# A change to a kernel

A Trainium2 kernel in raw Bass. Each change is traced through the code before it is run; then its result is given, and at the end why.

## The inputs

The reference program's inputs, by name, type and shape:

~~~text
x: float32 [32, 128, 128]
cond_1024: float32 [32, 128]
ctx_1024: float32 [32, 77, 128]
L0_xcond_W_mod: float32 [128, 768]
L0_xcond_b_mod: float32 [768]
L0_xcond_W_qkv: float32 [128, 384]
L0_xcond_b_qkv: float32 [384]
L0_xcond_W_proj: float32 [128, 128]
L0_xcond_b_proj: float32 [128]
L0_xcond_W_qc: float32 [128, 128]
L0_xcond_b_qc: float32 [128]
L0_xcond_W_kvc: float32 [128, 256]
L0_xcond_b_kvc: float32 [256]
L0_xcond_W_cproj: float32 [128, 128]
L0_xcond_b_cproj: float32 [128]
L0_xcond_W_mlp1: float32 [128, 512]
L0_xcond_b_mlp1: float32 [512]
L0_xcond_W_mlp2: float32 [512, 128]
L0_xcond_b_mlp2: float32 [128]
~~~

## The kernel

This version passes the check below. Parts that the changes do not touch are left out, as marked.

~~~python
from contextlib import ExitStack
import concourse.bass as bass
from concourse import mybir
B, T, C = 32, 128, 128
H, D = 16, 8
S = 77
F = 512
G = 2
NPAIR = B // G
GT, GS = G * T, G * S
NF = F // 128
MG = 4
NGRP = B // MG
NU = 4
BEATS = 2 * NU
# ... lines 16 to 18 left out
SCALE = float(D) ** -0.5
# ... lines 20 to 23 left out
HALF = 64
# ... lines 25 to 27 left out
def self_max(t):
    return ("here", t) if t < NU else None
def cross_max(t):
    return ("back2", t - NU) if t >= NU else None
def cross_exp(t):
    return ("back3", t - 1) if 1 <= t <= NU else None
def self_exp(t):
    return ("here", t - NU - 1) if t > NU else ("back1", NU - 1) if t == 0 else None
def cross_pv(t):
    return ("back3", t - 2) if 2 <= t <= NU + 1 else None
def self_pv(t):
    return ("here", t - NU - 2) if t > NU + 1 else ("back1", NU - 2 + t) if t <= 1 else None
# ... lines 40 to 43 left out
MISC = [("max_c1", "back3", 0), ("proj_c", "back4", 1),
# ... lines 45 to 60 left out
    def first(self, m=1):
        return isinstance(self.n, int) and self.n < m
# ... lines 63 to 66 left out
class Slot:
# ... lines 68 to 82 left out
    def use_before(self, uses, stream, u):
        at = next(n for n, (name, _, unit) in enumerate(uses) if (name, unit) == (stream, u))
        slot = self
        for _ in range(3 * len(uses)):
            at -= 1
            if at < 0:
                slot, at = slot.before(), at + len(uses)
            name, whose, unit = uses[at]
# ... lines 91 to 93 left out
    def job_before(self, name):
        names = [m[0] for m in MISC]
        slot, at = self, names.index("x1_t" if name == "x_t" else name)
        for _ in range(4 * len(MISC)):
            at -= 1
            if at < 0:
                slot, at = slot.before(), len(MISC) - 1
            job, whose, bank = MISC[at]
# ... lines 102 to 107 left out
def slots(engine, emit, between=None):
# ... lines 109 to 117 left out
def block_kernel(nc, x, cond, ctx, w_mod, b_mod, w_qkv, b_qkv, w_proj, b_proj, w_qc, b_qc, w_kvc, b_kvc,
                 w_cproj, b_cproj, w_mlp1, b_mlp1, w_mlp2, b_mlp2, out):
# ... lines 120 to 122 left out
    with es:
        def sb(name, shape, dt=f32):
            return es.enter_context(nc.sbuf_tensor(name, shape, dt))
        def pairbuf(name, shape, dt=f32):
            return [sb(f"{name}{i}", shape, dt) for i in range(2)]
        sems = {}
# ... lines 129 to 136 left out
        wproj_sb = sb("wproj_sb", [C, C])
        wqc_sb = sb("wqc_sb", [C, C])
        wkvc_sb = sb("wkvc_sb", [C, 2 * C])
        wcproj_sb = sb("wcproj_sb", [C, C])
# ... lines 141 to 144 left out
        bdh = sb("bdh", [C, 4])
        bv_sb = sb("bv_sb", [C, 2])
        bo_sb = sb("bo_sb", [C, 3])
        b1_sb = sb("b1_sb", [128, NF])
        bo2 = sb("bo2", [C, 2])
# ... lines 150 to 163 left out
        for kind, rows in (("x", T), ("ctx", S), ("x1", T)):
            ln[kind] = dict(rows=rows, stats=sb(f"{kind}_stats", [rows, G, 6]), mv=sb(f"{kind}_mv", [rows, G, 2]),
                            ve=sb(f"{kind}_ve", [rows, G]), rstd=sb(f"{kind}_rstd", [rows, G]),
                            xn=sb(f"{kind}_n", [rows, G, C]))
# ... lines 168 to 187 left out
        for kind in ("s", "c"):
            att[kind] = dict(sum=sb(f"{kind}_sum", [128, G, 2, T]),
                             rden=sb(f"{kind}_rden", [T, 2 * G, 8]),
                             o=sb(f"{kind}_o", [T, 2 * G, 8, D]))
# ... lines 192 to 212 left out
        wide = [es.enter_context(nc.psum_tensor(f"wide{i}", [128, 2, 512], f32)) for i in range(2)]
        ps_max, ps_st = wide
        ps_o = es.enter_context(nc.psum_tensor("ps_o", [128, 512], f32))
        ps_misc = [es.enter_context(nc.psum_tensor(f"ps_misc{i}", [128, 512], f32)) for i in range(3)]
        ps_nt, ps_yt = ps_misc[2], ps_misc[0]
        def y_bank(g):
            return ps_misc[2] if isinstance(g, int) and g == 0 else ps_o
        def h_bank(g, k):
            return wide[1 - k // 2 if isinstance(g, int) and g == 0 else k // 2][:, k % 2]
        for name in ("cond_in w_in wm_in wq_in bm_in bd_in b_in bc_in b1_in w12_in wc_in x_in0 x_in1 x_in2 x_in3 x_in4 c_in0 c_in1 c_in2 c_in3 c_in4 z_pool z_dve zq_set zk_set zv_set zvc_set "
                     "pad_set id_set wdh_set wdc_set cond_t condT_set "
                     "tanh_set silu_set mod_ps mod_set bo_ps bo_set gb_set gsrc_set g3_set k0_set g_ps g_set sel_set "
# ... lines 225 to 260 left out
        def bass_view(vt, keys):
            return bass.AP(vt, 0, [[G * H * 32, keys], [64, G * NM], [32 + 2 * D, 2], [1, D]])
        key_parts = [qkcp[:, 1, n].rearrange("c (b k) -> c b k", b=G)[:, :, 0:S] for n in range(3)]
        u32 = mybir.dt.uint32
        def stack(queue, dst, parts, name, chosen):
            for a, b in chosen:
                c = COMBOS.index((a, b))
                queue.dma_start(dst[c:128:ROWSTEP], parts[:].rearrange("c a p t -> c (a p) t")[:, a:b + 4:b + 3 - a]
                                ).then_inc(sems[name], 16)
        block = es.enter_context(nc.Block())
        @block.sync
        def _(sp):
            def o_rows(src):
                return src.rearrange("(j r m) c -> r j m c", r=2, m=2 * D)
            def halves(n, src, at, name):
                for s_ in range(2):
                    sp.dma_start(bdh[HALF * s_:HALF * (s_ + 1), n:n + 1],
                                 src[at:at + C].rearrange("(m s d o) -> s d m o", s=2, d=D, o=1)[s_]
                                 ).then_inc(sems[name], 16)
            def load_x(n):
                lo, hi = PIECES[n:n + 2]
                sp.dma_start(xs[:, lo:hi], x[lo:hi].rearrange("b t c -> t b c")).then_inc(sems[f"x_in{n}"], 16)
            def load_c(n):
                lo, hi = PIECES[n:n + 2]
                sp.dma_start(ctx_sb[:, lo:hi], ctx[lo:hi].rearrange("b t c -> t b c")).then_inc(sems[f"c_in{n}"], 16)
            sp.dma_start(cond_sb[:], cond).then_inc(sems["cond_in"], 16)
            sp.dma_start(wmod_sb[:], w_mod).then_inc(sems["wm_in"], 16)
# ... lines 288 to 293 stand in the diff
                sp.dma_start(dst[:], src).then_inc(sems["wc_in"], 16)
            load_c(0)
            with nc.allow_non_contiguous_dma(reason="bias columns"):
# ... lines 297 to 309 stand in the diff
                                 src[r * H:(r + 1) * H, b]).then_inc(sems[name], 16)
            def slot(s):
                a, h, f, e = (s.pair(n) for n in ("ahead", "here", "back2", "back3"))
                if f:
                    if f.first(2):
                        w(sp, "zq_set", 4)
                        w(sp, "zk_set", 4)
                    hold(sp, "kc2_set", f.n + 1)
                    hold(sp, "qch_set", f.n + 1)
                    if not f.first(2):
                        w(sp, "stc_ps", 2 * NU * (f.n - 1))
                    stack(sp, qkc_st[f.par], qkcp, f"qkc_in{f.par}", CROSS_ORDER[0])
                if e:
                    w(sp, "nmcT_set", 2 * e.n + 2)
                    max_rows(qkc_st[e.par], 1, nmcT, f"mc_in{e.par}1")
                if f:
                    w(sp, "qc1_set", f.n + 1)
                    stack(sp, qkc_st[f.par], qkcp, f"qkc_in{f.par}", CROSS_ORDER[1])
                    w(sp, "qc2_set", f.n + 1)
                    stack(sp, qkc_st[f.par], qkcp, f"qkc_in{f.par}", CROSS_ORDER[2])
                if h and h.second():
                    w(sp, "nmT_set", 2 * h.n + 1)
                    max_rows(qk_st[h.par], 0, nmT, f"m_in{h.par}0")
                if a:
# ... lines 334 to 339 left out
                    if not a.first(2):
                        w(sp, "st_ps", 2 * NU * (a.n - 1))
# ... lines 342 to 365 left out
                if s.left() == 1:
                    sp.dma_start(w1_sb[:], w_mlp1).then_inc(sems["w12_in"], 16)
                    sp.dma_start(w2_sb[:], w_mlp2.rearrange("(k f) c -> f k c", k=NF)).then_inc(sems["w12_in"], 16)
                    with nc.allow_non_contiguous_dma(reason="bias columns"):
# ... lines 370 to 387 left out
            w(sp, "stc_ps", 2 * NU * (p14.n - 1))
# ... lines 389 to 404 left out
            w(sp, "stc_ps", 2 * NU * (p15.n - 1))
# ... lines 406 to 418 left out
            def store(g, par):
                w(sp, "m_out_set", g + 1)
                src = m_out[par][:]
                at = bass.ds(g, 1) if not isinstance(g, int) else slice(g, g + 1)
                dst = out.rearrange("(g b) t c -> g t b c", b=MG)[at].rearrange("o t b c -> t (o b) c")
# ... lines 424 to 436 left out
        def _(pool):
# ... lines 438 to 448 left out
            nc.gpsimd.tensor_tensor(sel[:], ident16[:, 0:B], ident16[:, B:2 * B], ALU.add).then_inc(sems["sel_set"], 1)
            pool.wait_ge(sems["sel_set"], 1)
            nc.gpsimd.tensor_tensor(sel[:], sel[:], ident16[:, 2 * B:3 * B], ALU.add).then_inc(sems["sel_set"], 1)
            nc.gpsimd.memset(ones[:], 1.0)
            nc.gpsimd.memset(g_rows[:], 0.0).then_inc(sems["sel_set"], 1)
            def rstd(kind, p):
                L = ln[kind]
                w(pool, f"{kind}_mv_set", p.n + 1)
                nc.gpsimd.tensor_tensor(L["ve"][:], L["mv"][:, :, 1], eps_sb[0:L["rows"], 0:G],
                                        ALU.add).then_inc(sems[f"{kind}_ve_set"], 1)
# ... lines 459 to 461 left out
                nc.gpsimd.tensor_tensor(L["rstd"][:], L["ve"][:], mhalf[0:L["rows"], 0:G],
                                        ALU.pow).then_inc(sems[f"{kind}_rstd_set"], 1)
            def halves(p, rest, dst, name):
                nc.gpsimd.tensor_copy(dst[1], rest).then_inc(sems[f"{name}1_set"], 1)
                w(pool, f"{name}1_set", p.n + 1)
                nc.gpsimd.tensor_tensor(dst[2], rest, dst[1], ALU.subtract).then_inc(sems[f"{name}2_set"], 1)
# ... lines 468 to 477 left out
            def low(p, dst, rest, name):
                hold(pool, f"{name}r_set", p.n + 1)
                halves(p, rest, dst, name)
# ... lines 481 to 483 left out
            def split_max(p, b, mxt, nmt, counted, high, both, taken):
                if not p.first():
                    w(pool, taken, 2 * p.n + b - 1)
                hold(pool, counted, NU * p.n + 2 * b + 2)
# ... lines 488 to 490 left out
            def m_rstd_step(g):
                w(pool, "m_mv_set", g + 2)
                nc.gpsimd.tensor_tensor(m_ve[:], m_mv[:, :, 1], eps_sb[:, 0:MG], ALU.add).then_inc(sems["m_ve_set"], 1)
                w(pool, "m_ve_set", g + 1)
                nc.gpsimd.tensor_tensor(m_rstd[:], m_ve[:], mhalf[:, 0:MG], ALU.pow).then_inc(sems["m_rstd_set"], 1)
            def gated(p):
# ... lines 497 to 501 left out
                nc.gpsimd.tensor_tensor(wg[:], wproj_sb[:].unsqueeze(1).to_broadcast([C, G, C]), gate_bc[:, batches(p)],
# ... lines 503 to 510 left out
            def slot(s):
# ... lines 512 to 550 left out
                if a and a.first():
                    pool.wait_ge(sems["wc_in"], 16 * 2)
                    for n, src in ((2, wqc_sb), (3, wkvc_sb)):
                        for s_ in range(2):
                            last = nc.gpsimd.tensor_copy(
                                wdh[:, n, HALF * s_:HALF * (s_ + 1)].rearrange("c (d m) -> c d m", d=D),
                                src[:, 0:C].rearrange("c (m s d) -> c s d m", s=2, d=D)[:, s_])
# ... lines 558 to 565 left out
                    for vt in vc_m:
                        for s_ in range(2):
                            last = nc.gpsimd.memset(vt[0:S].rearrange("t b (m s) n -> t (b m) s n", s=2)[
                                :, :, s_, 2 * D * s_ + D:2 * D * s_ + D + 1], 1.0)
# ... lines 570 to 590 left out
        def _(dve):
# ... lines 592 to 594 left out
            nc.vector.tensor_copy(condT[:], ps_max[:, 0, 0:B]).then_inc(sems["condT_set"], 1)
            dve.wait_ge(sems["tanh_set"], 1)
            nc.vector.tensor_scalar(tanh_c[:], tanh_c[:], 0.5, 0.5, ALU.mult, ALU.add).then_inc(sems["silu_set"], 1)
            dve.wait_ge(sems["silu_set"], 1)
            nc.vector.tensor_tensor(siluT[:], tanh_c[:], condT[:], ALU.mult).then_inc(sems["silu_set"], 1)
            def tables(ks, n):
                dve.wait_ge(sems["mod_ps"], n)
                dve.wait_ge(sems["bm_in"], 16)
                for k in ks:
                    last = nc.vector.tensor_scalar(mod[:, k], ps_max[:, int(k < 2), k * B:(k + 1) * B], bmod_sb[:, k:k + 1],
                                                   1.0 if k in (1, 4) else 0.0, ALU.add, ALU.add)
                last.then_inc(sems["mod_set"], 1)
            def head_columns():
                dve.wait_ge(sems["wq_in"], 16)
                for n in range(2):
                    for s_ in range(2):
                        last = nc.vector.tensor_copy(
                            wdh[:, n, HALF * s_:HALF * (s_ + 1)].rearrange("c (d m) -> c d m", d=D),
                            wqkv_sb[:, n * C:(n + 1) * C].rearrange("c (m s d) -> c s d m", s=2, d=D)[:, s_])
                last.then_inc(sems["wdh_set"], 1)
            def key_sums():
                dve.wait_ge(sems["z_dve"], 2)
                for vt in v_m:
                    for s_ in range(2):
                        last = nc.vector.memset(vt[:].rearrange("t b (m s) n -> t (b m) s n", s=2)[
                            :, :, s_, 2 * D * s_ + D:2 * D * s_ + D + 1], 1.0)
                last.then_inc(sems["zv_set"], 1)
            def first_keys():
                dve.wait_ge(sems["qkx_set"], 1)
                nc.vector.tensor_copy(qkp[:, 1, 0], qkx[:, 1]).then_inc(sems["k0_set"], 1)
                dve.wait_ge(sems["k0_set"], 1)
                nc.vector.tensor_tensor(qkr[:, 1], qkx[:, 1], qkp[:, 1, 0], ALU.subtract).then_inc(sems["k0_set"], 1)
                dve.wait_ge(sems["k0_set"], 2)
                nc.vector.tensor_copy(qkp[:, 1, 1], qkr[:, 1]).then_inc(sems["k0_set"], 1)
                dve.wait_ge(sems["k0_set"], 3)
                nc.vector.tensor_tensor(qkp[:, 1, 2], qkr[:, 1], qkp[:, 1, 1], ALU.subtract).then_inc(sems["k0_set"], 1)
            def gate_rows(second):
                dve.wait_ge(sems["mod_set"], 2)
                nc.vector.tensor_copy(gsrc[:, 0:B], mod[:, 2])
# ... lines 634 to 640 stand in the diff
                nc.vector.tensor_copy(gsrc[:, 2 * B:NG], bo2[:, 1:2]).then_inc(sems["gsrc_set"], 1)
                dve.wait_ge(sems["gsrc_set"], 1)
                nc.vector.tensor_copy(g3[:, 0], gsrc[:]).then_inc(sems["g3_set"], 1)
                dve.wait_ge(sems["g3_set"], 1)
                nc.vector.tensor_tensor(gres[:], gsrc[:], g3[:, 0], ALU.subtract).then_inc(sems["g3_set"], 1)
                dve.wait_ge(sems["g3_set"], 2)
                nc.vector.tensor_copy(g3[:, 1], gres[:]).then_inc(sems["g3_set"], 1)
                dve.wait_ge(sems["g3_set"], 3)
# ... lines 649 to 655 stand in the diff
                L = ln[kind]
                for b in range(G):
                    last = nc.vector.bn_stats(L["stats"][:, b], src(b))
                last.then_inc(sems[f"{kind}_stats_set"], 1)
            def aggregate(kind, p):
                L = ln[kind]
                hold(dve, f"{kind}_stats_set", p.n + 1)
                for b in range(G):
                    last = nc.vector.bn_aggr(L["mv"][:, b], L["stats"][:, b])
                last.then_inc(sems[f"{kind}_mv_set"], 1)
            def normalise(kind, p, src, taken):
                L = ln[kind]
                w(dve, f"{kind}_rstd_set", p.n + 1)
                if not p.first():
                    w(dve, taken, p.n)
                for b in range(G):
                    nc.vector.tensor_scalar(L["xn"][:, b], src(b), L["mv"][:, b, 0:1], L["rstd"][:, b:b + 1],
                                            ALU.subtract, ALU.mult).then_inc(sems[f"{kind}_n_set"], 1)
            def arrived(name, p, pieces):
                if isinstance(p.n, int) and p.n in pieces:
                    for n in pieces[p.n]:
                        dve.wait_ge(sems[f"{name}{n}"], 16)
            def x_of(p):
                return lambda b: xs[:, batch(p, b)].rearrange("t o c -> t (o c)")
            def ctx_of(p):
                return lambda b: ctx_sb[:, batch(p, b)].rearrange("t o c -> t (o c)")
            def maxima(p, u, ready, mxt, keys, done, split):
                b, r = divmod(u, 2)
                w(dve, ready, 2 * (NU * p.n + u + 1))
                if r == 0 and not p.first():
                    w(dve, split, 2 * p.n + b - 1)
                src = ps_max[:].rearrange("q s (j k) -> q (s j) k", j=4)[:, :, 0:keys]
                nc.vector.reduce_max(mxt[:, b].rearrange("q (x r) -> q r x", r=2)[:, r], src, AX.X,
                                     negate=True).then_inc(sems[done], 1)
            def attention_out(p, kind, job, ready, rden_name, name, taken):
                src = ps_misc[BANK[job]][:].rearrange("q (r m x) -> q r m x", r=2 * G, x=2 * D)
                w(dve, ready, p.n + 1)
                nc.vector.reciprocal(att[kind]["rden"][:], src[:, :, :, D]).then_inc(sems[rden_name], 1)
# ... lines 694 to 696 left out
                nc.vector.tensor_tensor(att[kind]["o"][:], src[:, :, :, 0:D],
                                        att[kind]["rden"][:].unsqueeze(3).to_broadcast([T, 2 * G, 8, D]),
                                        ALU.mult).then_inc(sems[name], 1)
            def residual(p, ready, job, name):
                w(dve, ready, p.n + 1)
                nc.vector.tensor_tensor(xs[:, batches(p)], xs[:, batches(p)],
                                        ps_misc[BANK[job]][:, 0:GT].rearrange("t (b c) -> t b c", b=G),
                                        ALU.add).then_inc(sems[name], 1)
            def group(g):
                return bass.ds(MG * g, MG) if not isinstance(g, int) else slice(MG * g, MG * g + MG)
            def one(g, b):
                at = bass.ds(MG * g + b, 1) if not isinstance(g, int) else slice(MG * g + b, MG * g + b + 1)
                return xs[:, at].rearrange("t o c -> t (o c)")
# ... lines 710 to 731 left out
            def m_residual(g, par, first=False):
# ... lines 733 to 735 left out
                nc.vector.tensor_tensor(m_out[par][:], xs[:, group(g)],
                                        ps_yt[:, :].rearrange("t (b c) -> t b c", b=MG), ALU.add).then_inc(sems["m_out_set"], 1)
# ... lines 738 to 793 left out
            def m_modulate(g, par):
                w(dve, "m_nt_ps", g + 1)
                for b in range(MG):
                    at = MG * g + b
                    last = nc.vector.tensor_scalar(m_nT[par][:, b * T:(b + 1) * T], ps_nt[:, b * T:(b + 1) * T],
                                                   mod[:, 4, at:at + 1], mod[:, 3, at:at + 1], ALU.mult, ALU.add)
                last.then_inc(sems["m_nT_set"], 1)
            def m_gate(g, par):
                w(dve, "m_y_ps", g + 1)
                for b in range(MG):
                    at = MG * g + b
                    last = nc.vector.tensor_scalar(m_y[par][:, b * T:(b + 1) * T], y_bank(g)[:, b * T:(b + 1) * T],
                                                   mod[:, 5, at:at + 1], gb_m[:, at:at + 1], ALU.mult, ALU.add)
# ... lines 807 to 833 left out
            cross_maxima(p15, range(NU))
            cross_out(p14)
            m_gate(0, 0)
            residual(p14, "projc_ps", "proj_c", "x2_set")
            m_modulate(2, 0)
            cross_out(p15)
            w(dve, "x2_set", 8)
            m_norm(3, 1)
            residual(p15, "projc_ps", "proj_c", "x2_set")
            dve.wait_ge(sems["x2_set"], NPAIR)
            m_residual(0, 0, True)
            m_residual(1, 1, True)
            with dve.Fori(1, NGRP // 2 - 1) as i:
                m_norm(2 * i + 2, 0)
                m_residual(2 * i, 0)
                m_norm(2 * i + 3, 1)
                m_residual(2 * i + 1, 1)
            m_residual(NGRP - 2, 0)
            for n in range(2):
                lo = B - MG + 2 * n
                w(dve, "m_yt_ps", NGRP + n)
                w(dve, "out1", 16 * (NGRP // 2 - 1))
                nc.vector.tensor_tensor(m_out[1][:, 2 * n:2 * n + 2], xs[:, lo:lo + 2],
                                        ps_misc[2 * n][:, 0:GT].rearrange("t (b c) -> t b c", b=2),
                                        ALU.add).then_inc(sems["m_out_set"], 1)
        @block.scalar
# ... lines 860 to 870 stand in the diff
            nc.scalar.activation(m_rstd[:], eps_sb[:], ACT.Tanh)
# ... lines 872 to 881 stand in the diff
                    w(act, pv, NU * p.n + u - 1)
                nc.scalar.activation(dst[u % 2][:].rearrange("k x q -> k (x q)"), ps_st[:].rearrange("k s x -> k (s x)"),
                                     ACT.Exp, scale=SCALE).then_inc(sems[name], 1)
            def values(dst, keys, src):
                return nc.scalar.activation(
                    bass_view(dst, keys), src.rearrange("t (x s d) -> t x s d", s=2, d=D), ACT.Copy)
            def empty_max(p, b, job, ready, dst, name, loaded):
                w(act, ready, 2 * p.n + b + 1)
                if not p.first():
                    q = p.shift(-1)
                    w(act, f"{loaded}{q.par}{b}", 16 * 2 * (q.turn + 1))
                nc.scalar.activation(dst[:, b], ps_misc[BANK[job]][:].bitcast(bf16)[0:2 * H, 0:T],
                                     ACT.Copy).then_inc(sems[name], 1)
            def sums(p, kind, src, ready, name, taken):
                w(act, ready, NU * p.n + NU)
                if not p.first():
                    w(act, taken, p.n)
                nc.scalar.activation(att[kind]["sum"][:].rearrange("c b r q -> c (b r q)"), src[:, :],
                                     ACT.Copy).then_inc(sems[name], 1)
            def copy(dst, src, ready, p, name, taken):
                w(act, ready, p.n + 1)
                if not p.first():
                    w(act, taken, p.n)
                nc.scalar.activation(dst, src, ACT.Copy).then_inc(sems[name], 1)
            def one(tile, g, b):
                return tile[:, bass.ds(MG * g + b, 1) if not isinstance(g, int) else slice(MG * g + b, MG * g + b + 1)]
            def m_modulate(g, par):
                w(act, "m_nt_ps", g + 1)
                for b in range(MG):
                    last = nc.scalar.activation(m_nT[par][:, b * T:(b + 1) * T], ps_nt[:, b * T:(b + 1) * T], ACT.Identity,
                                                bias=one(mod[:, 3], g, b), scale=one(mod[:, 4], g, b))
                last.then_inc(sems["m_nT_set"], 1)
            def m_gelu(g, par, chunks=range(NF)):
                if isinstance(g, int) and g == 0:
                    act.wait_ge(sems["b1_in"], 16)
                for k in chunks:
                    w(act, "m_h_ps", NF * g + k + 1)
                    nc.scalar.activation(hT[par][:, k], h_bank(g, k), ACT.Gelu_apprx_tanh,
                                         bias=b1_sb[:, k:k + 1]).then_inc(sems["m_hT_set"], 1)
            def m_gate(g, par):
                w(act, "m_y_ps", g + 1)
                for b in range(MG):
                    last = nc.scalar.activation(m_y[par][:, b * T:(b + 1) * T], ps_o[:, b * T:(b + 1) * T], ACT.Identity,
                                                bias=one(gb_m, g, b), scale=one(mod[:, 5], g, b))
                last.then_inc(sems["m_y_set"], 1)
            def spread(n, src):
                w(act, "gbc_ps", n + 1)
                nc.scalar.activation(gate_bc[:, 4 * n:4 * n + 4].rearrange("p b c -> p (b c)"), src,
                                     ACT.Copy).then_inc(sems["gbc_set"], 1)
            def modulated(a):
# ... lines 932 to 937 left out
                for b in range(G):
                    last = nc.scalar.activation(xmT[:, b * T:(b + 1) * T],
                                                ps_misc[BANK["x_t"]][:, GT + b * T:GT + (b + 1) * T], ACT.Identity,
                                                bias=column(mod[:, 0], a, b), scale=column(mod[:, 1], a, b))
                last.then_inc(sems["xmT_set"], 1)
            def biased(a):
                w(act, "qk_ps", a.n + 1)
                src = ps_misc[BANK["qk"]]
                if a.first():
                    act.wait_ge(sems["bd_in"], 16 * 4)
# ... lines 948 to 951 left out
                nc.scalar.activation(qkx[:, 0], src[:, 0:GT], ACT.Identity, bias=bdh[:, 0:1])
                nc.scalar.activation(qkx[:, 1], src[:, GT:2 * GT], ACT.Identity,
                                     bias=bdh[:, 1:2]).then_inc(sems["qkx_set"], 1)
            def slot(s):
                a, h, d, f, e, z = (s.pair(n) for n in ("ahead", "here", "back1", "back2", "back3", "back4"))
                for t in range(BEATS):
# ... lines 958 to 971 left out
                    if t == 5 and h:
                        empty_max(h, 1, "max_s1", "mts_ps", nmT, "nmT_set", "m_in")
                    if t == 6 and d:
                        w(act, "kvc_ps", d.n + 1)
                        src = ps_misc[BANK["kv_c"]]
                        if d.first():
                            act.wait_ge(sems["zvc_set"], 1)
                            act.wait_ge(sems["bc_in"], 16 * 4)
                        else:
                            w(act, "kcr_set", d.n)
                        nc.scalar.activation(kcx[:], src[:, 0:GS], ACT.Identity, bias=bdh[:, 3:4])
                        if not d.first(2):
                            w(act, "pvc_ps", NU * (d.n - 1))
                        values(vc_m[d.par], S, src[0:S, GS:GS + G * C]).then_inc(sems["kvc0_set"], 1)
                    if t == 7 and d:
                        w(act, "x1t_ps", d.n + 1)
                        nc.scalar.activation(x1T[:], ps_misc[BANK["x1_t"]][:, 0:GT], ACT.Copy).then_inc(sems["x1T_set"], 1)
                    if t == 7 and f:
                        empty_max(f, 0, "max_c0", "mtc_ps", nmcT, "nmcT_set", "mc_in")
                    use = s.unit(self_exp(t))
                    if use:
                        exps(*use, "st_ps", p_s, "exp_set", "pv_ps")
                    use = s.unit(cross_exp(t))
                    if use:
# ... lines 996 to 1002 stand in the diff
                        w(act, "v_ps", a.n + 1)
                        if a.first():
                            act.wait_ge(sems["zv_set"], 1)
                        if not a.first(2):
                            w(act, "pv_ps", NU * (a.n - 1))
                        values(v_m[a.par], T, ps_misc[BANK["v"]][:, 0:G * C]).then_inc(sems["v_set"], 1)
                    if t == 5 and e:
                        sums(e, "c", ps_o, "pvc_ps", "sumc_set", "oct_ps")
                    if t == 7 and d:
                        w(act, "qc_ps", d.n + 1)
                        if d.first():
                            act.wait_ge(sems["bc_in"], 16 * 4)
                            act.wait_ge(sems["pad_set"], 1)
                        else:
                            q = d.shift(-1)
                            w(act, f"qkc_in{q.par}", 16 * NCMB * (q.turn + 1))
                        nc.scalar.activation(qkcp[:, 0, 0], ps_misc[BANK["q_c"]][:, 0:GT], ACT.Identity,
                                             bias=bdh[:, 2:3]).then_inc(sems["qch_set"], 1)
                        if not d.first():
                            w(act, "qcr_set", d.n)
                        nc.scalar.activation(qcx[:], ps_misc[BANK["q_c"]][:, 0:GT], ACT.Identity,
                                             bias=bdh[:, 2:3]).then_inc(sems["qc0_set"], 1)
                if a and a.first():
                    modulated(a.shift(1))
                    w(act, "k0_set", 4)
# ... lines 1028 to 1035 stand in the diff
                    exps(p, u, "stc_ps", p_c, "expc_set", "pvc_ps")
            def cross_max_rows(p, b):
                empty_max(p, b, f"max_c{b}", "mtc_ps", nmcT, "nmcT_set", "mc_in")
            def cross_rows(p):
                copy(ocT[:], ps_misc[BANK["obc_t"]][:, 0:GT], "obct_ps", p, "ocT_set", "projc_ps")
            p12, p13, p14, p15 = LAST[-4:]
            cross_rows(p12)
            exps(p15, NU - 1, "st_ps", p_s, "exp_set", "pv_ps")
            cross_max_rows(p13, 1)
            cross_exps(p13, [0])
            sums(p15, "s", ps_o, "pv_ps", "sum_set", "ot_ps")
            copy(cT[:], ps_misc[BANK["ctx_t"]][:, 0:GS], "ctxt_ps", p15, "cT_set", "kvc_ps")
            cross_exps(p13, [1])
            w(act, "kvc_ps", p15.n + 1)
            w(act, "kcr_set", p15.n)
            nc.scalar.activation(kcx[:], ps_misc[0][:, 0:GS], ACT.Identity, bias=bdh[:, 3:4]).then_inc(sems["kcl_set"], 1)
            copy(oT[:], ps_misc[BANK["ob_t"]][:, 0:GT], "obt_ps", p15, "oT_set", "proj_ps")
            cross_exps(p13, [2, 3])
            sums(p13, "c", ps_o, "pvc_ps", "sumc_set", "oct_ps")
            values(vc_m[p15.par], S, ps_misc[0][0:S, GS:GS + G * C]).then_inc(sems["kvc0_set"], 1)
            w(act, "x1t_ps", p15.n + 1)
            nc.scalar.activation(x1T[:], ps_misc[BANK["x1_t"]][:, 0:GT], ACT.Copy).then_inc(sems["x1T_set"], 1)
            w(act, "qc_ps", p15.n + 1)
            w(act, f"qkc_in{p14.par}", 16 * NCMB * (p14.turn + 1))
            nc.scalar.activation(qkcp[:, 0, 0], ps_misc[2][:, 0:GT], ACT.Identity,
                                 bias=bdh[:, 2:3]).then_inc(sems["qch_set"], 1)
            w(act, "qcr_set", p15.n)
            nc.scalar.activation(qcx[:], ps_misc[2][:, 0:GT], ACT.Identity, bias=bdh[:, 2:3]).then_inc(sems["qc0_set"], 1)
# ... lines 1064 to 1073 left out
            sums(p14, "c", ps_o, "pvc_ps", "sumc_set", "oct_ps")
# ... lines 1075 to 1077 left out
            sums(p15, "c", ps_o, "pvc_ps", "sumc_set", "oct_ps")
# ... lines 1079 to 1090 left out
            for b in range(MG):
                w(act, "m_y_ps", NGRP + b // 2)
                nc.scalar.activation(m_y[1][:, b * T:(b + 1) * T],
                                     (ps_misc[1] if b < 2 else ps_o)[:, b % 2 * T:(b % 2 + 1) * T], ACT.Identity,
                                     bias=one(gb_m, NGRP - 1, b), scale=one(mod[:, 5], NGRP - 1, b)
                                     ).then_inc(sems["m_y_set"], 1)
        @block.tensor
        def _(pe):
            mm, tr = nc.tensor.matmul, nc.tensor.transpose
            pe.wait_ge(sems["id_set"], 1)
            pe.wait_ge(sems["cond_in"], 16)
            tr(ps_max[:, 0, 0:B], cond_sb[:], ident[0:B, 0:B]).then_inc(sems["cond_t"], 1)
            pe.wait_ge(sems["silu_set"], 2)
            pe.wait_ge(sems["wm_in"], 16)
            for k in range(6):
                last = mm(ps_max[:, int(k < 2), k * B:(k + 1) * B], wmod_sb[:, k * C:(k + 1) * C], siluT[:], start=True, stop=True)
# ... lines 1107 to 1115 left out
            def scores(p, u, st, keys, counted):
                b, r = divmod(u, 2)
                for j in range(4):
                    for s_ in range(2):
                        lo, m = HALF * s_, 2 * j + r
                        last = mm(ps_max[:, s_, j * T:j * T + keys], st[p.par][lo:lo + KROWS, m, 0, b * T:(b + 1) * T],
# ... lines 1122 to 1124 left out
            def scores_t(p, u, st, counted):
                b, r = divmod(u, 2)
                for j in range(4):
                    for s_ in range(2):
                        lo, m = HALF * s_, 2 * j + r
                        last = mm(ps_st[:, s_, j * T:(j + 1) * T], st[p.par][lo:lo + HALF, m, 1, b * T:(b + 1) * T],
                                  st[p.par][lo:lo + HALF, m, 0, b * T:(b + 1) * T], start=True, stop=True)
                        if j == 3:
                            last.then_inc(sems[counted], 1)
            def values(p, u, probs, vt, counted):
                b, r = divmod(u, 2)
                at = u * T
                for s_ in range(2):
                    for j in range(4):
                        last = mm(ps_o[32 * j:32 * j + 32, at:at + T], vt[p.par][:, b, 4 * j + 2 * r + s_],
                                  probs[u % 2][:, 4 * s_ + j], start=(s_ == 0), stop=(s_ == 1))
                last.then_inc(sems[counted], 1)
            def spread(n, dst):
                if n == 0:
                    w(pe, "g_set", 1)
                    w(pe, "sel_set", 3)
                if n >= 2:
                    w(pe, "gbc_set", n - 1)
                for k in range(4):
                    b = 4 * n + k
                    last = mm(dst[:, k * C:(k + 1) * C], sel[:, b:b + 1].to_broadcast([128, 128]), g_rows[:, 0],
                              start=True, stop=True)
                last.then_inc(sems["gbc_ps"], 1)
            def ring_free(s, uses, stream, u, names):
                before = s.use_before(uses, stream, u)
                if before:
                    name, q, unit = before
                    w(pe, names[name], NU * q.n + unit + 1)
# ... lines 1158 to 1164 left out
            def m_up(g, par, first=False, chunks=range(NF)):
# ... lines 1166 to 1168 left out
                for k in chunks:
                    if first:
                        w(pe, *(("expc_set", NU * (NPAIR - 2)) if k < 2 else ("mxc_set", NU * (NPAIR - 1))))
                    else:
                        w(pe, "m_hT_set", NF * g - NF + k + 1)
                    mm(h_bank(g, k), w1_sb[:, k * 128:(k + 1) * 128], m_nT[par][:], start=True,
                       stop=True).then_inc(sems["m_h_ps"], 1)
            def m_down(g, par, first=False, chunks=range(NF)):
                if not first:
                    w(pe, "m_y_set", g)
                for k in chunks:
                    w(pe, "m_hT_set", NF * g + k + 1)
                    last = mm(y_bank(g)[:, :], w2_sb[:, k], hT[par][:, k], start=(k == 0), stop=(k == NF - 1))
# ... lines 1182 to 1192 left out
            def transposed(dst, kind, p, rows, counted, at=0):
                for b in range(G):
                    w(pe, f"{kind}_n_set", G * p.n + b + 1)
                    last = tr(dst[:, at + b * rows:at + (b + 1) * rows], ln[kind]["xn"][:, b], ident[0:rows, 0:rows])
                last.then_inc(sems[counted], 1)
            def flip(dst, p, srcs, ready, counted):
                w(pe, ready, p.n + 1)
                for n, src in enumerate(srcs):
# ... lines 1201 to 1207 left out
            def project(dst, p, weights, src, ready, counted, cols=GT):
                w(pe, ready, p.n + 1)
                mm(dst[:, 0:cols], weights, src, start=True, stop=True).then_inc(sems[counted], 1)
# ... lines 1211 to 1238 left out
            def self_values(p, u):
                w(pe, "exp_set", NU * p.n + u + 1)
                values(p, u, p_s, v_m, "pv_ps")
            def cross_values(p, u):
                w(pe, "expc_set", NU * p.n + u + 1)
                values(p, u, p_c, vc_m, "pvc_ps")
            def cross_proj(dst, z):
                w(pe, "ocT_set", z.n + 1)
                for i in range(0, T, 32):
                    mm(dst[i:i + 32, 0:G * C], ones[:, i:i + 32], g_rows[:, 2].unsqueeze(1).to_broadcast([128, G, C]),
                       start=True, stop=False)
                for b in range(G):
                    for i in range(0, T, 32):
                        last = mm(dst[i:i + 32, b * C:(b + 1) * C], ocT[:, b * T + i:b * T + i + 32], wcproj_sb[:],
                                  start=False, stop=(b == G - 1))
                last.then_inc(sems["projc_ps"], 1)
            def self_proj(dst, d):
                w(pe, "oT_set", d.n + 1)
                w(pe, "wg_set", d.n + 1)
                for b in range(G):
                    for i in range(0, T, 32):
                        mm(dst[i:i + 32, b * C:(b + 1) * C], selp[:, b:b + 1].to_broadcast([128, 32]), g_rows[:, 1],
                           start=True, stop=False)
                    for i in range(0, T, 32):
                        last = mm(dst[i:i + 32, b * C:(b + 1) * C], oT[:, b * T + i:b * T + i + 32], wg[:, b],
                                  start=False, stop=True)
                last.then_inc(sems["proj_ps"], 1)
            def context_kv(dst, d):
# ... lines 1267 to 1269 left out
                for i in range(0, C, 32):
                    mm(dst[i:i + 32, 0:GS], wdh[:, 3, i:i + 32], cT[:], start=True, stop=True)
                for b in range(G):
                    for i in range(0, S, 32):
                        n = min(32, S - i)
                        last = mm(dst[i:i + n, GS + b * C:GS + (b + 1) * C], cT[:, b * S + i:b * S + i + n],
                                  wkvc_sb[:, C:2 * C], start=True, stop=True)
                last.then_inc(sems["kvc_ps"], 1)
            def slot(s):
                far, a, h, d, f, e, z = (s.pair(n) for n in ("far", "ahead", "here", "back1", "back2", "back3", "back4"))
                for t in range(BEATS):
# ... lines 1281 to 1310 left out
                    def rows_v():
                        dst = bank(s, "v")
                        for b in range(G):
                            last = mm(dst[:, b * C:(b + 1) * C], xmT[:, b * T:(b + 1) * T], wqkv_sb[:, 2 * C:3 * C],
                                      start=True, stop=True)
                        last.then_inc(sems["v_ps"], 1)
                    def rows_qk(s):
# ... lines 1318 to 1322 left out
                        mm(dst[:, 0:GT], wdh[:, 0], xmT[:], start=True, stop=True)
                        mm(dst[:, GT:2 * GT], wdh[:, 1], xmT[:], start=True, stop=True).then_inc(sems["qk_ps"], 1)
                    if t == 1 and a and not a.second():
                        rows_qk(s)
                    if t == 3 and d:
                        flip_out(bank(s, "ob_t"), "s", d, "o_set", "obt_ps")
                        transposed(bank(s, "ctx_t"), "ctx", d, S, "ctxt_ps")
                    if t == 3 and a:
                        rows_v()
                    if t == 4 and h:
                        max_t(bank(s, "max_s1"), h, 1, nm, "nm_set", "mts_ps")
                    if t == 4 and d:
                        self_proj(bank(s, "proj"), d)
                    if t == 5 and d:
                        context_kv(bank(s, "kv_c"), d)
                    if t == 6 and f:
                        max_t(bank(s, "max_c0"), f, 0, nmc, "nmc_set", "mtc_ps")
                    if t == 6 and e:
                        flip_sums(bank(s, "oc_t"), "c", e, "sumc_set", "oct_ps")
                    if t == 6 and far and not far.second():
                        transposed(bank(s, "x_t"), "x", far, T, "xt_ps", GT)
                    if t == 6 and d:
                        w(pe, "x1_set", d.n + 1)
                        transposed(bank(s, "x1_t"), "x1", d, T, "x1t_ps")
                    if t == 7 and d:
# ... lines 1348 to 1372 stand in the diff
                w(pe, name, count(p))
                return ps_misc[number]
            s16, s17, s18 = (Slot(n // 2, n % 2) for n in range(NPAIR, NPAIR + 3))
            p12, p13, p14, p15 = LAST[-4:]
            exp_scores(s16, (p15, NU - 1), "self")
            self_values(p15, 2)
            after("x1_t", p14, 2)
            m_transpose(0, 0, True)
            max_t(after("q_c", p14, 0), p13, 1, nmc, "nmc_set", "mtc_ps")
            cross_proj(after("obc_t", p12, 1), p12)
            exp_scores(s16, (p13, 0), "cross")
            self_values(p15, 3)
            transposed(after("max_c1", p13, 0), "ctx", p15, S, "ctxt_ps")
            exp_scores(s16, (p13, 1), "cross")
            flip_sums(after("proj_c", p12, 1), "s", p15, "sum_set", "ot_ps")
            w(pe, "sum_set", NPAIR)
            cross_values(p13, 0)
            context_kv(after("ctx_t", p15, 0), p15)
            exp_scores(s16, (p13, 2), "cross")
            w(pe, "m_nT_set", 1)
            flip_out(ps_misc[2], "s", p15, "o_set", "obt_ps")
            cross_values(p13, 1)
            self_proj(after("ob_t", p15, 2), p15)
            exp_scores(s16, (p13, 3), "cross")
# ... lines 1397 to 1439 left out
            w(pe, "mxc_set", NU * NPAIR)
# ... lines 1441 to 1454 left out
            w(pe, "expc_set", NU * NPAIR)
# ... lines 1456 to 1477 left out
            for n in range(2):
                for k in range(NF):
                    last = mm((ps_misc[1], ps_o)[n][:, 0:GT], w2_sb[:, k], hT[1][:, k, n * GT:(n + 1) * GT],
# ... lines 1481 to 1488 left out
_INS = ["x", "cond_1024", "ctx_1024"] + ["L0_xcond_" + n for n in (
    "W_mod", "b_mod", "W_qkv", "b_qkv", "W_proj", "b_proj", "W_qc", "b_qc", "W_kvc", "b_kvc", "W_cproj", "b_cproj",
    "W_mlp1", "b_mlp1", "W_mlp2", "b_mlp2")]
# ... lines 1492 to 1505 left out
~~~

## The check

Each version is built for the chip and then run in the instruction-level simulator with its race detector on. The run must end, and the outputs must be finite and agree with the reference within bounds. A version can fail by a data race, a semaphore race, a deadlock, NaN or inf, wrong values, a read of memory that it has not written, or a refusal by the build. The simulator fills memory that was never written with NaN and refuses most reads of bytes that still belong to an earlier tile.

## Change 1, to the kernel above

~~~diff
--- before.py
+++ after.py
@@ -288,6 +288,11 @@
             load_x(0)
             sp.dma_start(wqkv_sb[:], w_qkv).then_inc(sems["wq_in"], 16)
             load_x(1)
+            with nc.allow_non_contiguous_dma(reason="bias columns"):
+                halves(0, b_qkv, 0, "bd_in")
+                halves(1, b_qkv, C, "bd_in")
+            for r in range(2):
+                sp.dma_start(wproj_sb[r * C // 2:(r + 1) * C // 2], o_rows(w_proj)[r]).then_inc(sems["w_in"], 16)
             for r in range(2):
                 sp.dma_start(wcproj_sb[r * C // 2:(r + 1) * C // 2], o_rows(w_cproj)[r]).then_inc(sems["w_in"], 16)
             for dst, src in ((wqc_sb, w_qc), (wkvc_sb, w_kvc)):
@@ -297,13 +302,6 @@
                 halves(2, b_qc, 0, "bc_in")
                 halves(3, b_kvc, 0, "bc_in")
             load_x(2)
-            with nc.allow_non_contiguous_dma(reason="bias columns"):
-                for n, (src, at) in enumerate(((b_qkv, 2 * C), (b_kvc, C))):
-                    for r in range(2):
-                        sp.dma_start(bv_sb[r * C // 2:(r + 1) * C // 2, n:n + 1],
-                                      o_rows(src[at:at + C].rearrange("(c o) -> c o", o=1))[r]).then_inc(sems["b_in"], 16)
-                for n, src in enumerate((b_proj, b_cproj, b_mlp2)):
-                    sp.dma_start(bo_sb[:, n:n + 1], src.rearrange("(c o) -> c o", o=1)).then_inc(sems["b_in"], 16)
             def max_rows(dst, b, src, name):
                 for r in range(2):
                     sp.dma_start(dst[KROWS + r:128:HALF, :, 0, b * T:(b + 1) * T],
@@ -634,7 +632,7 @@
                 normalise("x", second, x_of(second), "xt_ps")
                 first_keys()
                 dve.wait_ge(sems["bo_ps"], 1)
-                nc.vector.tensor_tensor(bo2[:], ps_max[:, 1, 0:2], bo_sb[:, 0:2], ALU.add).then_inc(sems["bo_set"], 1)
+                nc.vector.tensor_tensor(bo2[:], ps_o[:, 0:2], bo_sb[:, 0:2], ALU.add).then_inc(sems["bo_set"], 1)
                 nc.vector.tensor_scalar(gb_m[:], mod[:, 5], bo_sb[:, 2:3], None, ALU.mult).then_inc(sems["gb_set"], 1)
                 dve.wait_ge(sems["bo_set"], 1)
                 nc.vector.tensor_scalar(gsrc[:, B:2 * B], mod[:, 2], bo2[:, 0:1], None, ALU.mult)
@@ -649,7 +647,7 @@
                 nc.vector.tensor_tensor(g3[:, 2], gres[:], g3[:, 1], ALU.subtract).then_inc(sems["g3_set"], 1)
                 dve.wait_ge(sems["g_ps"], 1)
                 dve.wait_ge(sems["sel_set"], 3)
-                rows = ps_max[:, 1].bitcast(bf16)
+                rows = ps_o[:].bitcast(bf16)
                 nc.vector.tensor_copy(g_rows[0:3 * B, 0:2].rearrange("r n c -> r (n c)"), rows[0:3 * B, C:3 * C])
                 nc.vector.tensor_copy(g_rows[0:3, 2], rows[0:3, 3 * C:4 * C]).then_inc(sems["g_set"], 1)
             def stats(kind, p, src):
@@ -860,11 +858,6 @@
         def _(act):
             def o_rows(src):
                 return src.rearrange("(j r m) c -> r j m c", r=2, m=2 * D)
-            def halves(n, src, at, name):
-                for s_ in range(2):
-                    act.dma_start(bdh[HALF * s_:HALF * (s_ + 1), n:n + 1],
-                                  src[at:at + C].rearrange("(m s d o) -> s d m o", s=2, d=D, o=1)[s_]
-                                  ).then_inc(sems[name], 16)
             with nc.allow_non_contiguous_dma(reason="bias columns"):
                 act.dma_start(bmod_sb[:], b_mod.rearrange("(k c) -> c k", k=6)).then_inc(sems["bm_in"], 16)
             act.wait_ge(sems["z_pool"], 3)
@@ -872,10 +865,12 @@
             act.wait_ge(sems["condT_set"], 1)
             nc.scalar.activation(tanh_c[:], condT[:], ACT.Tanh, scale=0.5).then_inc(sems["tanh_set"], 1)
             with nc.allow_non_contiguous_dma(reason="bias columns"):
-                halves(0, b_qkv, 0, "bd_in")
-                halves(1, b_qkv, C, "bd_in")
-            for r in range(2):
-                act.dma_start(wproj_sb[r * C // 2:(r + 1) * C // 2], o_rows(w_proj)[r]).then_inc(sems["w_in"], 16)
+                for n, (src, at) in enumerate(((b_qkv, 2 * C), (b_kvc, C))):
+                    for r in range(2):
+                        act.dma_start(bv_sb[r * C // 2:(r + 1) * C // 2, n:n + 1],
+                                      o_rows(src[at:at + C].rearrange("(c o) -> c o", o=1))[r]).then_inc(sems["b_in"], 16)
+                for n, src in enumerate((b_proj, b_cproj, b_mlp2)):
+                    act.dma_start(bo_sb[:, n:n + 1], src.rearrange("(c o) -> c o", o=1)).then_inc(sems["b_in"], 16)
             def exps(p, u, ready, dst, name, pv):
                 w(act, ready, 2 * (NU * p.n + u + 1))
                 if u >= 2 or not p.first():
@@ -996,7 +991,7 @@
                         exps(*use, "stc_ps", p_c, "expc_set", "pvc_ps")
                     if t == 1 and d:
                         sums(d, "s", ps_o, "pv_ps", "sum_set", "ot_ps")
-                    if t in (2, 3) and h and h.first():
+                    if t < NU and h and h.first():
                         for n in range(2):
                             spread(2 * t + n, ps_st[:, n])
                     if t == 4 and a:
@@ -1028,8 +1023,6 @@
                     w(act, "qk2_set", 1)
                     stack(act, qk_st[0], qkp, "qk_in0", SELF_ORDER[2])
                     biased(a.shift(1))
-                    for n in range(4):
-                        spread(n, ps_st[:, n % 2])
             slots(act, slot)
             def cross_exps(p, units):
                 for u in units:
@@ -1348,25 +1341,23 @@
                         project(bank(s, "q_c"), d, wdh[:, 2], x1T[:], "x1T_set", "qc_ps")
                     if t == 7 and e:
                         flip_out(bank(s, "obc_t"), "c", e, "oc_set", "obct_ps")
-                    if h and h.first() and t in (2, 3):
+                    if h and h.first() and t < NU:
                         for n in range(2):
                             spread(2 * t + n, ps_st[:, n])
                     if t == 4 and a and a.first():
                         pe.wait_ge(sems["mod_set"], 2)
                         pe.wait_ge(sems["w_in"], 16 * 4)
                         pe.wait_ge(sems["b_in"], 16 * 7)
-                        mm(ps_max[:, 1, 0:1], wproj_sb[:], bv_sb[:, 0:1], start=True, stop=True)
-                        mm(ps_max[:, 1, 1:2], wcproj_sb[:], bv_sb[:, 1:2], start=True, stop=True).then_inc(sems["bo_ps"], 1)
+                        mm(ps_o[:, 0:1], wproj_sb[:], bv_sb[:, 0:1], start=True, stop=True)
+                        mm(ps_o[:, 1:2], wcproj_sb[:], bv_sb[:, 1:2], start=True, stop=True).then_inc(sems["bo_ps"], 1)
                         transposed(bank(s, "x_t"), "x", far, T, "xt_ps", GT)
                         rows_qk(Slot(s.i, s.k + 1))
                         pe.wait_ge(sems["g3_set"], 4)
-                        rows = ps_max[:, 1].bitcast(bf16)
+                        rows = ps_o[:].bitcast(bf16)
                         for n in range(2):
                             for i in range(3):
                                 tr(rows[i * B:(i + 1) * B, (n + 1) * C:(n + 2) * C], g3[:, i, n * B:(n + 1) * B], ident16[:])
                         tr(rows[0:3, 3 * C:4 * C], g3[:, :, 2 * B], ident16[:]).then_inc(sems["g_ps"], 1)
-                        for n in range(4):
-                            spread(n, ps_st[:, n % 2])
             slots(pe, slot)
             def after(job, p, number):
                 name, count = EMPTIED[job]
~~~

### Trace

1. The hunks, in order.
 - SP prelude: adds `halves(0..1)` into `bdh` columns 0 and 1 on `bd_in`, and two `wproj_sb` loads on `w_in`.
 - SP prelude: drops the four `bv_sb` and three `bo_sb` loads on `b_in`.
 - DVE `gate_rows`: `bo2` reads `ps_o[:, 0:2]` instead of `ps_max[:, 1, 0:2]`.
 - DVE `gate_rows`: `rows` becomes `ps_o[:].bitcast(bf16)`.
 - ACT: its own `halves` helper is removed.
 - ACT prelude: drops the `bdh` and `wproj_sb` loads, gains the `bv_sb` and `bo_sb` loads on `b_in`.
 - ACT slot: spreads run for `t < NU` (0..3) instead of 2 and 3, using `ps_st`, `gbc_ps`, `gbc_set`.
 - ACT tail of the `a.first()` slot: four spreads removed.
 - PE: same spread range; the bias products and the g3 transposes move to `ps_o`; four tail spreads removed.

2. DMA counts. `bd_in`: `halves` issues two DMAs, called twice, 4 x 16 = 64, and `biased` waits `16 * 4`. `w_in`: two for `wproj_sb` plus two for `wcproj_sb` give 64, against `16 * 4`. `b_in`: 2 x 2 for `bv_sb` plus 3 for `bo_sb` give 112, against `16 * 7`. Every wait printed takes the full total, so completion order within a shared semaphore does not matter. `bc_in` is untouched.

3. Names and legality of the moved loads. SP defines `halves` and `o_rows` ahead of the added lines, and ACT keeps `o_rows`, whose body matches SP's. No printed ACT line still calls the removed `halves`. The bias loads remain inside `allow_non_contiguous_dma`. The destinations `bv_sb[r * C // 2:(r + 1) * C // 2, n:n + 1]` are partitions 0:64 and 64:128. Plain copies from SP or ACT are both HWDGE, according to the Trainium skill's "DMA: Bandwidth & Descriptors". No cast is added.

4. Who reads the moved data? PE reads `wproj_sb` and `bv_sb` after `w_in` 64 and `b_in` 112. DVE reads `bo_sb` after `bo_ps`, which PE increments behind those two waits, so `bo_sb` has landed. `gb_m` reads `bo_sb[:, 2:3]` under the same wait. ACT's `biased` reads `bdh` columns 0 and 1 after `bd_in`. Pool's `gated` reads `wproj_sb` and `gate_bc`. Its waits are left out, but any ready `gate_bc` descends from `g_set`, hence `g_ps`, hence PE past `w_in` 64.

5. Could the ACT loads come too late and close a cycle? ACT issues them after `condT_set` and its own Tanh. `condT` comes from the first PE transpose, before PE's `b_in` wait, and needs neither `bv_sb` nor `bo_sb`. No cycle. SP's printed prelude holds no wait, so `bd_in` fills without help.

6. `ps_o` in the `a.first()` slot, t = 4. PE writes fp32 columns 0 and 1, then increments `bo_ps`. DVE reads them into `bo2`, incrementing `bo_set`. DVE then goes through `gsrc_set` and `g3_set` to 4. PE waits `g3_set` 4 before the first `tr` into `ps_o`. Thus the DVE read ends before PE writes the bank again. Next, PE increments `g_ps` on the last transpose, and DVE waits `g_ps` 1 before reading `rows`. Each PE/DVE handover of the bank is semaphored.

7. Shape and bits. `ps_o` is [128, 512] fp32, so the bitcast gives 1024 bf16 columns, the same as one bank of `ps_max`. The last slice is `3 * C:4 * C` = 384:512. Outputs start at partitions 0, 32 and 64, with even runs of 128 two-byte elements. Does the second bias product clear the first one's bits? It clears bits, not data, per the skill's "PSUM — Partial Sum Buffer", and neither product accumulates. The first value survives. The later narrow DVE accesses are reads of PSUM, with writes going to SBUF `g_rows`.

8. Is `ps_o` taken by somebody else then? Printed users are `values`, `sums`, and the MLP (`y_bank`, ACT's `m_gate`, and the lines of the last group on PE and ACT). `self_pv(t)` gives "here" only for t > 5, or back1 for t <= 1. In the `a.first()` slot there is no here, back1, back2 or back3, so none runs. The first `values` comes at t = 6 of the `h.first()` slot. By then PE has run `spread(0, ...)`, whose `w(pe, "g_set", 1)` follows DVE's second read of `rows`. DVE attaches `g_set` to the second copy; the two copies are in order on a strict FIFO queue, and both accesses are reads of `ps_o`, finished before PE proceeds. Lines 1107 to 1115 are left out and could name the bank, but nothing printed does.

9. Does vacating `ps_max` expose it? Formerly PE waited `g_set` in the prelude before the first scores. Now scores into `ps_max` at t = 0 may come before `g_set`. Who still reads `ps_max`? Only DVE `tables`; each call increments `mod_set` on its last operation, and PE waits `mod_set` 2 at t = 4 of the preceding slot. `gate_rows` uses that same count to read `mod[:, 2]` and `mod[:, 5]`, and no longer names `ps_max`. The old hazard has left together with the old bank.

10. Spread handshake by hand. t = 0: PE spreads 0 and 1 into banks 0 and 1; ACT drains them, `gbc_set` 1 and 2. t = 1: PE spread 2 waits `gbc_set` 1 and spread 3 waits 2, supplied by ACT at t = 0. t = 2: spreads 4 and 5 wait 3 and 4, from ACT at t = 1. t = 3: spreads 6 and 7 wait 5 and 6, from ACT at t = 2. ACT waits `gbc_ps` n + 1 each time, and both engines go 0..7 once. The bank is n % 2 as before, so bank reuse is always behind the drain. `gate_bc` columns 0:32 are all filled.

11. Is `ps_st` free at t = 0 and 1 of the first here slot? `self_exp(0)` asks for back1 and `cross_exp` for back3; neither pair exists. `self_exp` first gives "here" at t = 5. Spreads 6 and 7 at t = 3 were already the last ones, so the handover to `scores_t` is the same handover; its exact wait is left out.

12. Cycles through the delayed spreads. PE in the prelude waits `xmT_set` for p1 inside `rows_qk` (lines partly left out), which ACT supplies through `modulated(a.shift(1))` before `k0_set` 4. DVE supplies `k0_set` in `first_keys`, before `bo_ps`. PE then waits `g3_set` 4, from DVE. ACT's `biased(a.shift(1))` needs `qk_ps` 2, which PE increments before that. ACT then enters t = 0 and needs PE's spread 0, which needs `g_set` from DVE. The chain is acyclic. At t = 1 PE `rows_qk` is skipped, as `a` is second. Pool's `gated` could wait `gbc_set` too early in its order; its call site is left out, while spreads 4 to 7 already came in this slot.

13. Weighing. The riskiest new access is DVE's read of `rows` in `ps_o` against the first `values` into that bank; `w(pe, "g_set", 1)` in `spread(0, ...)` closes it. The remaining doubt is Pool's hidden wait on `gbc_set` and the hidden early PE lines. The printed code shows no fault, so the forecast is a pass.

Verdict before the run: it passes the check (chance of passing: 85 in 100).

### Result

The version passed the check.

## Why change 1 passed

A near version failed with a data race:

~~~text
PsumBankConflict: PSUM bank conflict (core 0): PE WRITE(wide0) and the earlier DVE READ(wide0) both use PSUM bank 1, partitions 0-31, and nothing orders them: the earlier instruction is DVE instruction #48 and engine PE is only synchronized with DVE instructions through #46.
Prior Instruction I-1295 : DVE TensorCopy out=[dt.bfloat16@g_rows_set+256:[[384, 3], [1, 128]]] in=[dt.bfloat16@wide0_set+1408:[[2048, 3], [1, 128]]]  update:S[g_set]++1
[cut]
~~~

From that version to this one:

~~~diff
--- before.py
+++ after.py
@@ -633,5 +633,5 @@
                 first_keys()
                 dve.wait_ge(sems["bo_ps"], 1)
-                nc.vector.tensor_tensor(bo2[:], ps_max[:, 1, 0:2], bo_sb[:, 0:2], ALU.add).then_inc(sems["bo_set"], 1)
+                nc.vector.tensor_tensor(bo2[:], ps_o[:, 0:2], bo_sb[:, 0:2], ALU.add).then_inc(sems["bo_set"], 1)
                 nc.vector.tensor_scalar(gb_m[:], mod[:, 5], bo_sb[:, 2:3], None, ALU.mult).then_inc(sems["gb_set"], 1)
                 dve.wait_ge(sems["bo_set"], 1)
@@ -648,5 +648,5 @@
                 dve.wait_ge(sems["g_ps"], 1)
                 dve.wait_ge(sems["sel_set"], 3)
-                rows = ps_max[:, 1].bitcast(bf16)
+                rows = ps_o[:].bitcast(bf16)
                 nc.vector.tensor_copy(g_rows[0:3 * B, 0:2].rearrange("r n c -> r (n c)"), rows[0:3 * B, C:3 * C])
                 nc.vector.tensor_copy(g_rows[0:3, 2], rows[0:3, 3 * C:4 * C]).then_inc(sems["g_set"], 1)
@@ -1349,10 +1349,10 @@
                         pe.wait_ge(sems["w_in"], 16 * 4)
                         pe.wait_ge(sems["b_in"], 16 * 7)
-                        mm(ps_max[:, 1, 0:1], wproj_sb[:], bv_sb[:, 0:1], start=True, stop=True)
-                        mm(ps_max[:, 1, 1:2], wcproj_sb[:], bv_sb[:, 1:2], start=True, stop=True).then_inc(sems["bo_ps"], 1)
+                        mm(ps_o[:, 0:1], wproj_sb[:], bv_sb[:, 0:1], start=True, stop=True)
+                        mm(ps_o[:, 1:2], wcproj_sb[:], bv_sb[:, 1:2], start=True, stop=True).then_inc(sems["bo_ps"], 1)
                         transposed(bank(s, "x_t"), "x", far, T, "xt_ps", GT)
                         rows_qk(Slot(s.i, s.k + 1))
                         pe.wait_ge(sems["g3_set"], 4)
-                        rows = ps_max[:, 1].bitcast(bf16)
+                        rows = ps_o[:].bitcast(bf16)
                         for n in range(2):
                             for i in range(3):
~~~

The risky point is the bank that holds the bias products and the transposed `g3` rows while DVE still reads it. Once the four prelude spreads are gone, PE no longer meets `w(pe, "g_set", 1)` before the next slot's early work, so self `scores` may write `ps_max` before DVE has copied `rows`. In the near version `rows` was `ps_max[:, 1].bitcast(bf16)`. Its message pairs a PE write of `wide0`, bank 1, with the earlier DVE TensorCopy that increments `g_set`, and says PE is synchronized with DVE only through #46. The PE write is likely the first `scores` into `ps_max[:, s_]`.

Here `rows` is `ps_o[:].bitcast(bf16)`. The printed next writer of `ps_o` is `values`, first at t = 6 of the first here slot, after PE has passed `w(pe, "g_set", 1)` in `spread(0, ...)` at t = 0. `g_set` sits on the second copy of a strict FIFO engine. `bo_ps` and `g3_set` order the earlier handovers. The deciding rule is the message's: two engines on one PSUM bank and the same partitions need an order. The PSUM skill page asks the same per bank and quadrant.

The trace in hindsight. The forecast was right. Steps 8 and 9 decided it: the wait on `g_set` now comes ahead of the first `values`, and `ps_max` has lost its late DVE reader. Step 9 is false in "Only DVE `tables`": the DVE copy into `condT` also reads `ps_max`, and so does `maxima` later. The `condT` copy does no harm, because PE waits `silu_set` 2, which DVE reaches after it. Step 12 is right about `qk_ps` 2: `biased(a.shift(1))` waits for it, and PE's `rows_qk` for the next slot stands before its wait on `g3_set` 4. That step's wait on `xmT_set` leans on left-out lines of `rows_qk`. Steps 8, 11 and 12 also rested on left-out lines: early PE lines, the `scores_t` wait and Pool's `gated`. The pass settles these doubts for the simulator only; the chip was not run.

To carry over. When a change removes or delays a block whose wait also held back later writers of a PSUM bank, list every reader of that bank and check that its next writer on another engine still waits for the last read, or that the data now sits in a bank whose next writer does.
